# A change to a kernel

A Trainium2 kernel in raw Bass. Each change is traced through the code before it is run; then its result is given, and at the end why.

## The inputs

From the reference program:

~~~python
kernel_name = 'mk_rec_standalone_d1_rec_r8_13c186'
_drawn_inputs = setup_inputs
def setup_inputs(seed: int=0):
    np.random.seed(seed)
    _w = jnp.asarray
    def _rec_inputs():
        import jax
        import jax.numpy as jnp
        _rk = jax.random.key(seed)
        r_x = jax.random.randint(jax.random.fold_in(_rk, 1), (512, 26, 8), 0, 125000, jnp.int32)
        return r_x
    r_x = _rec_inputs()
    def _L0_rec_setup():
        import jax, jax.numpy as jnp
        import numpy as np
        V = 125000
        D = 64
        F = 26
        L = 8
        B = 512
        IN_DIM = F * D
        HIDDENS = (1024, 1024, 512)
        key = jax.random.key(seed)
        ks = jax.random.split(key, 4 + 4 * len(HIDDENS))
        inp = {}
        inp['x'] = jax.random.randint(ks[0], (B, F, L), 0, V, dtype=jnp.int64)
        inp['emb_table'] = jax.random.normal(ks[1], (V, D), dtype=jnp.float32) * 0.01
        ki = 2
        for i, h in enumerate(HIDDENS):
            inp[f'w1_{i}'] = jax.random.normal(ks[ki], (IN_DIM, h), dtype=jnp.float32) * 0.02
            inp[f'b1_{i}'] = jnp.zeros((h,), dtype=jnp.float32)
            inp[f'w2_{i}'] = jax.random.normal(ks[ki + 1], (h, IN_DIM), dtype=jnp.float32) * 0.02
            inp[f'b2_{i}'] = jnp.zeros((IN_DIM,), dtype=jnp.float32)
            ki += 2
        inp['lin_w'] = jax.random.normal(ks[ki], (IN_DIM, 1), dtype=jnp.float32) * 0.02
        inp['lin_b'] = jnp.zeros((1,), dtype=jnp.float32)
        return inp
    _L0_rec_all = _L0_rec_setup()
    _L0_rec_in = {k: v for k, v in _L0_rec_all.items() if k in ('emb_table', 'w1_0', 'b1_0', 'w2_0', 'b2_0', 'w1_1', 'b1_1', 'w2_1', 'b2_1', 'w1_2', 'b1_2', 'w2_2', 'b2_2', 'lin_w', 'lin_b')}
    del _L0_rec_all
    return {'r_x': r_x, 'L0_rec_emb_table': _L0_rec_in['emb_table'], 'L0_rec_w1_0': _L0_rec_in['w1_0'], 'L0_rec_b1_0': _L0_rec_in['b1_0'], 'L0_rec_w2_0': _L0_rec_in['w2_0'], 'L0_rec_b2_0': _L0_rec_in['b2_0'], 'L0_rec_w1_1': _L0_rec_in['w1_1'], 'L0_rec_b1_1': _L0_rec_in['b1_1'], 'L0_rec_w2_1': _L0_rec_in['w2_1'], 'L0_rec_b2_1': _L0_rec_in['b2_1'], 'L0_rec_w1_2': _L0_rec_in['w1_2'], 'L0_rec_b1_2': _L0_rec_in['b1_2'], 'L0_rec_w2_2': _L0_rec_in['w2_2'], 'L0_rec_b2_2': _L0_rec_in['b2_2'], 'L0_rec_lin_w': _L0_rec_in['lin_w'], 'L0_rec_lin_b': _L0_rec_in['lin_b']}
def setup_inputs(seed=0):
    import zlib
    import numpy as np
    out = dict(_drawn_inputs(seed))
    spreads = {'L0_rec_b1_0': (0.0, 0.8),
     'L0_rec_b2_0': (0.0, 0.429),
     'L0_rec_b1_1': (0.0, 0.8),
     'L0_rec_b2_1': (0.0, 0.8),
     'L0_rec_b1_2': (0.0, 2.0),
     'L0_rec_b2_2': (0.0, 2.0)}
    factors = {'L0_rec_emb_table': 8.0,
     'L0_rec_w1_0': 8.0,
     'L0_rec_w2_0': 8.0,
     'L0_rec_w1_1': 8.0,
     'L0_rec_w1_2': 6.874,
     'L0_rec_w2_2': 3.453}
    for name, (base, spread) in spreads.items():
        noise = np.random.default_rng([zlib.crc32(name.encode()), seed]).standard_normal(out[name].shape)
        drawn = base * np.exp(spread * noise) if base else spread * noise
        out[name] = jnp.asarray(drawn.astype(out[name].dtype))
    for name, factor in factors.items():
        out[name] = (out[name] * factor).astype(out[name].dtype)
    return out
~~~

## The kernel

This version passes the check below. Lines that stand in the diff are not repeated here, as marked.

~~~python
from contextlib import ExitStack
import concourse.bass as bass
from concourse import mybir
F32 = mybir.dt.float32
I32 = mybir.dt.int32
ALU = mybir.AluOpType
ACT = mybir.ActivationFunctionType
AX = mybir.AxisListType
P = 128
BATCH, FIELDS, LOOKUPS, DIM = 512, 26, 8, 64
IN_DIM = FIELDS * DIM
HIDDENS = (1024, 1024, 512)
LAYERS = len(HIDDENS)
FC = IN_DIM // P
FPC = P // DIM
HC = [h // P for h in HIDDENS]
QUADS = 4
# ... lines 18 to 34 stand in the diff
        self.first, self.width, self.base, self.chunks = first, width, base, chunks
class Tile:
# ... lines 37 to 47 stand in the diff
        quads = QUADS // self.side
        if quads > 1:
            return [Block(s * QUAD, QUAD, s * QCHUNKS, QCHUNKS) for s in range(quads)]
        return [Block(0, 2 * P, 0, 2), Block(2 * P, QUAD - 2 * P, 2, 1)]
    def rests(self):
        quads = QUADS // self.side
        return [(j, s * QUAD + QCHUNKS * P) for j in range(self.side) for s in range(quads)]
    def order(self, blocks, chunks):
        share = chunks // self.side
        return [(j * share + block.base + i, u) for u, block in enumerate(blocks)
                for j in range(self.side) for i in range(block.chunks)]
    def h_order(self, n):
        return self.order(self.h_blocks(n), HC[n])
# ... lines 61 to 91 stand in the diff
        self.columns = ALL[t].columns
        self.after = 0
def lay_out_chunks():
    chunks, held, at = [], [0] * RING, 0
    index = 0
    for tile in ALL:
        if tile.last:
            at = 0
        for k in range(FC):
            limit = LAST_RING if tile.last else RING
            if at + tile.columns > limit:
                at = 0
            chunk = Chunk(tile.t, k, at, index)
            chunk.after = max(held[at:at + tile.columns])
            for c in range(at, at + tile.columns):
                held[c] = len(chunks) + 1
# ... lines 108 to 151 stand in the diff
        def sem(name):
            return ctx.enter_context(nc.semaphore(name))
# ... lines 154 to 171 stand in the diff
            area = slot - SLOTS
            if area < RING // AREA:
                return rows[:, area * AREA * DIM:area * AREA * DIM + width]
            at = area - RING // AREA
            if at < 2:
                return w2[0][:, at, 0:width]
            at -= 2
            return w2[0][:, 2 + at // 3, at % 3 * 512:at % 3 * 512 + width]
# ... lines 180 to 193 stand in the diff
        bags_turned = sem("bags_turned")
        bags_copied = sem("bags_copied")
        bank_done = sem("bank_done")
        bank_copied = sem("bank_copied")
# ... lines 198 to 204 stand in the diff
        block = ctx.enter_context(nc.Block())
        @block.sync
        def _(sp):
            sp.dma_start(idx_all[:, 0:LOADED_FIRST], idx_d[:, 0:LOADED_FIRST]).then_inc(first_idx_in, 16)
# ... lines 209 to 230 stand in the diff
        @block.gpsimd
# ... lines 232 to 238 stand in the diff
                for g in range(chunk.columns):
                    nc.gpsimd.indirect_dma_start(
                        rows[:, (chunk.begin + g) * DIM:(chunk.begin + g + 1) * DIM], None, table_d,
                        bass.IndirectOffsetOnAxis(ap=idx_all[:, chunk.index + g:chunk.index + g + 1], axis=0),
                    ).then_inc(rows_in[at % LANDINGS], 16)
        @block.vector
        def _(dve):
            def add_rows(t, k):
                at = t * FC + k
                chunk = CHUNKS[at]
                dve.wait_ge(rows_in[at % LANDINGS], landed(at))
                if t and k == 0:
                    dve.wait_ge(bags_turned, bag_units_before(t))
                gathered = rows[:, chunk.begin * DIM:(chunk.begin + chunk.columns) * DIM]
                nc.vector.tensor_reduce(
# ... lines 254 to 333 stand in the diff
                nc.scalar.activation(y[:, 0:m], lin_ps[0:1, 0:m], ACT.Sigmoid,
                                     bias=lin_b[0:1, 0:1]).then_inc(y_ready, 1)
                if not tile.last:
                    act.wait_ge(y_ready, t + 1)
                    act.dma_start(out_d[:, FIRST_ROW[t]:FIRST_ROW[t] + m], y[:, 0:m]).then_inc(stored, 16)
# ... lines 339 to 464 stand in the diff
    import numpy as np
    import concourse.bacc as bacc
    from concourse.bass_utils import run_bass_kernel_spmd
    def given(name):
        return np.ascontiguousarray(inputs["L0_rec_" + name])
    x = np.asarray(inputs["r_x"])
    def by_partition(tile):
        part = x[FIRST_ROW[tile.t]:FIRST_ROW[tile.t] + tile.m]
        part = part.reshape(tile.m, FIELDS, tile.side, tile.lookups).transpose(2, 0, 1, 3)
        return part.reshape(P, FIELDS * tile.lookups)
    idx = np.ascontiguousarray(np.concatenate([by_partition(tile) for tile in ALL], axis=1))
    consts = np.zeros((P, CONSTS), np.float32)
    consts[:, IDENT:IDENT + P] = np.eye(P)
    consts[:, HALVES:HALVES + P // 2] = np.tile(np.eye(P // 2), (2, 1))
    consts[:, QUARTERS:QUARTERS + P // 4] = np.tile(np.eye(P // 4), (4, 1))
    def on_partitions(a):
        return a.reshape(-1, P).T
    params = np.ascontiguousarray(np.concatenate(
        [on_partitions(given(f"b1_{n}")) for n in range(3)] + [on_partitions(given(f"b2_{n}")) for n in range(3)]
        + [on_partitions(given("lin_w"))], axis=1))
    def quads(w):
        rows = w.shape[0]
# ... lines 487 to 493 stand in the diff
        arrays[f"w2_{n}"] = quads(given(f"w2_{n}"))
    nc = bacc.Bacc("TRN2", target_bir_lowering=False, num_devices=1)
# ... lines 496 to 502 stand in the diff
~~~

## The check

Each version is built for the chip and then run in the instruction-level simulator with its race detector on. The run must end, and the outputs must be finite and agree with the reference within bounds. A version can fail by a data race, a semaphore race, a deadlock, NaN or inf, wrong values, a read of memory that it has not written, or a refusal by the build. The simulator fills memory that was never written with NaN and refuses most reads of bytes that still belong to an earlier tile.

## Change 1, to the kernel above

~~~diff
--- before.py
+++ after.py
@@ -18,17 +18,18 @@
 QCHUNKS = FC // QUADS
 REST = P // QUADS
 QUAD = QCHUNKS * P + REST
-TILES = [128, 128, 128, 64, 32, 32]
+TILES = [32, 128, 128, 128, 64, 32]
 LAST = len(TILES) - 1
 FIRST_ROW = [sum(TILES[:t]) for t in range(len(TILES))]
-REDUCED_AFTER = [[1] * 6, [1] * 6, [2] * 6, [2] * 6, [1] * 6, [0] * 6]
-EARLY = [0] + [sum(r) for r in REDUCED_AFTER[:-1]]
-BAG_UNITS = [[4, 4, 4, 1]] * 5 + [[4, 4, 4, 1]]
-RING, LAST_RING = 80, 32
+ASIDE = {(128, 64): [1, 2, 2, 2, 2], (64, 32): [1, 2, 3, 2, 2]}
+REDUCED = {(32, 128): [0, 1, 1, 0], (128, 128): [0, 2, 2, 1], (128, 64): [1, 4, 4, 1], (64, 32): [1, 5, 4, 1]}
+REDUCED_IN = [REDUCED[pair] for pair in zip(TILES, TILES[1:])] + [[0] * 4]
+REDUCED_BEFORE = [0] + [sum(r) for r in REDUCED_IN[:-1]]
+BAG_UNITS = [4, 4, 4, 1]
+RING, LAST_RING = 64, 32
 AREA = 16
 LOADED_FIRST = 2 * FPC * LOOKUPS
-SLOTS = 6
-SLABS = LAYERS * FC
+SLOTS = 7
 HEAD = 2
 class Block:
     def __init__(self, first, width, base, chunks):
@@ -37,11 +38,16 @@
     def __init__(self, t):
         self.t, self.m = t, TILES[t]
         self.side = P // self.m
+        self.small = self.side > 1
         self.lookups = LOOKUPS // self.side
         self.columns = FPC * self.lookups
         self.last = t == LAST
+        self.aside = sum(ASIDE.get((TILES[t - 1], self.m), [])) if t else 0
+        self.bag_units = [1] * FC if self.small else BAG_UNITS
     def h_blocks(self, n):
         share = HIDDENS[n] // self.side
+        if self.small and n == 0:
+            return [Block(0, share, 0, share // P)]
         width = max(P, share // 2)
         return [Block(at, width, at // P, width // P) for at in range(0, share, width)]
     def f_blocks(self):
@@ -61,31 +67,54 @@
     def f_order(self):
         return self.order(self.f_blocks(), FC - 1) + [(FC - 1, len(self.f_blocks()))]
     def bag_order(self):
-        units = BAG_UNITS[self.t]
-        return list(enumerate(u for u, count in enumerate(units) for _ in range(count)))
-    def slabs(self):
-        return [(n, k) for n in range(LAYERS) for k, _ in (self.f_order() if n else self.bag_order())]
-    def h_bankwise(self, n):
-        return {1: 3, 2: 1, 4: 4}[self.side]
-    def f_bankwise(self, n):
-        return HC[n] // 2 if self.side == 4 else 4
+        return list(enumerate(u for u, count in enumerate(self.bag_units) for _ in range(count)))
+    def blocks_of(self, p):
+        return self.f_blocks() if p % 2 else self.h_blocks(p // 2)
+    def order_of(self, p):
+        if p % 2:
+            return self.h_order(p // 2)
+        return self.f_order() if p else self.bag_order()
+    def bankwise(self, p):
+        if p % 2:
+            return HC[p // 2] // 2 if self.side == 4 else 4
+        return {1: 3, 2: 1, 4: 4 if p else 1}[self.side]
+    def head(self, p):
+        return HEAD if p and len(self.blocks_of(p - 1)) > 1 else 0
+    def steps(self, p):
+        count, blocks = len(self.order_of(p)), len(self.blocks_of(p))
+        begin, head, whole = (0 if p else self.aside), self.head(p), count - self.bankwise(p)
+        return ([(at, 0) for at in range(begin, head)]
+                + [(at, s) for at in range(begin, whole) for s in range(1 if at < head else 0, blocks)]
+                + [(at, s) for s in range(blocks) for at in range(max(begin, whole), count) if s or at >= head])
+    def turns_at(self, p):
+        whole = len(self.order_of(p)) - self.bankwise(p)
+        return self.steps(p).index((whole + (self.bankwise(p) - 1) // 2, 1)) if len(self.blocks_of(p)) > 1 else None
+    def aside_at(self, p):
+        counts = [] if self.last or not ALL[self.t + 1].aside else ASIDE[self.m, TILES[self.t + 1]]
+        if not p or not counts or not counts[p - 1]:
+            return {}, {}
+        done, count = sum(counts[:p - 1]), counts[p - 1]
+        begin, end = self.head(p), len(self.steps(p)) - 2
+        if p % 2 == 0:
+            units = [u for _, u in self.order_of(p)]
+            begin = self.steps(p).index((units.index(1), 0))
+        if self.turns_at(p) is not None:
+            end = min(end, self.turns_at(p))
+        turned = {begin + (end - begin) * i // count: done + i for i in range(count)}
+        multiplied = {begin + (end - begin) * (2 * i + 1) // (2 * count) + 1: done + i for i in range(count)}
+        return turned, multiplied
 ALL = [Tile(t) for t in range(len(TILES))]
-def units_before(t, n=0, features=False):
-    at = 0
-    for tile in ALL[:t]:
-        at += sum(len(tile.h_blocks(i)) + len(tile.f_blocks()) + 1 for i in range(LAYERS))
-    tile = ALL[t]
-    at += sum(len(tile.h_blocks(i)) + len(tile.f_blocks()) + 1 for i in range(n))
-    return at + (len(tile.h_blocks(n)) if features else 0)
-def banks_before(t, n=0, features=False):
-    at = 0
-    for tile in ALL[:t]:
-        at += sum(len(tile.h_blocks(i)) + len(tile.f_blocks()) for i in range(LAYERS))
-    tile = ALL[t]
-    at += sum(len(tile.h_blocks(i)) + len(tile.f_blocks()) for i in range(n))
-    return at + (len(tile.h_blocks(n)) if features else 0)
+def units_before(t, p=0):
+    def of(tile, q):
+        return len(tile.blocks_of(q)) + q % 2
+    return sum(of(tile, q) for tile in ALL[:t] for q in range(2 * LAYERS)) + sum(of(ALL[t], q) for q in range(p))
+def features_before(t, n=0):
+    return sum(LAYERS * (len(tile.f_blocks()) + 1) for tile in ALL[:t]) + n * (len(ALL[t].f_blocks()) + 1)
+def banks_before(t, p=0):
+    return (sum(len(tile.blocks_of(q)) for tile in ALL[:t] for q in range(2 * LAYERS))
+            + sum(len(ALL[t].blocks_of(q)) for q in range(p)))
 def bag_units_before(t):
-    return sum(len(BAG_UNITS[i]) for i in range(t))
+    return sum(len(tile.bag_units) for tile in ALL[:t])
 class Chunk:
     def __init__(self, t, k, begin, index):
         self.t, self.k, self.begin, self.index = t, k, begin, index
@@ -108,44 +137,51 @@
             chunks.append(chunk)
             at += tile.columns
             index += tile.columns
-    return chunks
-CHUNKS = lay_out_chunks()
+    return chunks, held
+CHUNKS, HELD = lay_out_chunks()
 COLUMNS = sum(c.columns for c in CHUNKS)
 LANDINGS = 20
 def landed(at):
     return sum(16 * CHUNKS[i].columns for i in range(at % LANDINGS, at + 1, LANDINGS))
-def home(tile, i):
-    if not tile.last or i < FC:
-        return i % SLOTS
-    ring = [at % SLOTS for at in range(FC - SLOTS, FC)]
+def lay_out_slabs():
+    uses = []
+    for tile in ALL:
+        for p in range(2 * LAYERS):
+            order, last = tile.order_of(p), len(tile.blocks_of(p)) - 1
+            multiplied = tile.aside_at(p)[1]
+            for i, (at, s) in enumerate(tile.steps(p)):
+                if p % 2 == 0 and s == last:
+                    uses.append((tile.t, p // 2, order[at][0]))
+                if i in multiplied:
+                    uses.append((tile.t + 1, 0, multiplied[i]))
+    return uses
+USES = lay_out_slabs()
+USE = {use: i for i, use in enumerate(USES)}
+def lay_out_homes():
     areas = [SLOTS + a for a in range(RING // AREA)]
     w2 = SLOTS + len(areas)
-    inner = areas[LAST_RING // AREA:] + ring + areas[:LAST_RING // AREA] + [w2, w2 + 1]
-    if i < 2 * FC:
-        return inner[i - FC]
-    return w2 + 2 + i - 2 * FC
-def loads(t, i):
-    slot = home(ALL[t], i)
-    return (sum(home(ALL[b], at) == slot for b in range(t) for at in range(SLABS))
-            + sum(home(ALL[t], at) == slot for at in range(i + 1)))
-def used_before(t, i):
-    slot = home(ALL[t], i)
-    for b in range(t, -1, -1):
-        for at in reversed(range(i if b == t else SLABS)):
-            if home(ALL[b], at) == slot:
-                return b * SLABS + at + 1
-    return 0
+    inner = USE[LAST, 1, ALL[LAST].f_order()[0][0]]
+    ring = [(inner + i) % SLOTS for i in range(SLOTS)]
+    ends = areas[LAST_RING // AREA:] + ring + areas[:LAST_RING // AREA]
+    ends += [w2 + i for i in range(len(USES) - inner - len(ends))]
+    return [i % SLOTS for i in range(inner)] + ends
+HOMES = lay_out_homes()
+def loads(i):
+    return HOMES[:i + 1].count(HOMES[i])
+def used_before(i):
+    return max([at + 1 for at in range(i) if HOMES[at] == HOMES[i]], default=0)
 IDENT, HALVES, QUARTERS = 0, P, P + P // 2
 CONSTS = P + P // 2 + P // 4
 B1 = [0, HC[0], HC[0] + HC[1]]
 B2 = [sum(HC) + FC * n for n in range(3)]
 LIN_W = sum(HC) + 3 * FC
 PARAMS = LIN_W + FC
+BIAS_ROWS = 2 * LAYERS * QUADS
 def of_block(ap, tile, block):
     return ap.rearrange("p (j c) b -> p c j b", j=tile.side)[:, block.base:block.base + block.chunks]
 def by_side(ap, tile, block):
     return ap[:, 0:block.chunks * P].rearrange("p (i j b) -> p i j b", i=block.chunks, j=tile.side)
-def recommender(nc, idx_d, table_d, consts_d, params_d, lin_b_d, w1_d, w2_d, out_d):
+def recommender(nc, idx_d, table_d, consts_d, params_d, biases_d, lin_b_d, w1_d, w2_d, out_d):
     with ExitStack() as ctx:
         def sb(name, shape, dt=F32):
             return ctx.enter_context(nc.sbuf_tensor(name, shape, dt))
@@ -154,18 +190,23 @@
         idx_all = sb("idx_all", [P, COLUMNS], I32)
         rows = sb("rows", [P, RING * DIM])
         bags = sb("bags", [P, FC, P])
-        feat = sb("feat", [P, FC, P])
+        feats = [sb("feat0", [P, FC, P]), sb("feat1", [P, FC, P // 2])]
         hidden = sb("hidden", [P, max(HC), P])
         by_batch = sb("by_batch", [P, QUADS * QUAD])
-        summed = [sb(f"summed{i}", [P, 512]) for i in range(2)]
         consts = sb("consts", [P, CONSTS])
         params = sb("params", [P, PARAMS])
+        biases = sb("biases", [BIAS_ROWS, QUAD])
         lin_b = sb("lin_b", [1, 1])
         y = sb("y", [1, P])
         slots = [sb(f"slot{i}", [P, max(HIDDENS)]) for i in range(SLOTS)]
         w2 = [sb(f"w2_{n}_sb", [P, HC[n], IN_DIM]) for n in range(3)]
         ident = consts[:, IDENT:IDENT + P]
         sums = {2: consts[:, HALVES:HALVES + P // 2], 4: consts[:, QUARTERS:QUARTERS + P // 4]}
+        places = []
+        for tile in ALL:
+            places.append(1 - places[-1] if tile.aside else 0)
+        def feat_of(tile):
+            return feats[places[tile.t]][:, :, 0:tile.m]
         def slab_at(slot, width):
             if slot < SLOTS:
                 return slots[slot][:, 0:width]
@@ -180,14 +221,18 @@
         def bank(name):
             return ctx.enter_context(nc.psum_tensor(name, [P, 512], F32))
         acc = [bank(f"acc{i}") for i in range(QUADS)]
+        first_acc = bank("first_acc")
         turned = [bank(f"turned{i}") for i in range(2)]
         lin_ps = bank("lin_ps")
+        def sum_of(tile, p, s):
+            return first_acc if tile.small and p == 0 else acc[s]
+        def bag_bank(tile, u):
+            return lin_ps if u < tile.aside else turned[u % 2]
         first_idx_in = sem("first_idx_in")
         idx_in = sem("idx_in")
         small_in = sem("small_in")
         w2_in = [sem(f"w2_{n}_in") for n in range(3)]
-        homes = sorted({home(tile, i) for tile in ALL for i in range(SLABS)})
-        slab_in = {slot: sem(f"slab_in{slot}") for slot in homes}
+        slab_in = {slot: sem(f"slab_in{slot}") for slot in sorted(set(HOMES))}
         slabs_used = sem("slabs_used")
         rows_in = [sem(f"rows_in{i}") for i in range(LANDINGS)]
         rows_added = sem("rows_added")
@@ -198,7 +243,6 @@
         unit_turned = sem("unit_turned")
         unit_added = sem("unit_added")
         unit_ready = sem("unit_ready")
-        residual_ready = sem("residual_ready")
         lin_done = sem("lin_done")
         y_ready = sem("y_ready")
         stored = sem("stored")
@@ -209,22 +253,18 @@
             sp.dma_start(idx_all[:, LOADED_FIRST:], idx_d[:, LOADED_FIRST:]).then_inc(idx_in, 16)
             sp.dma_start(consts[:, :], consts_d).then_inc(small_in, 16)
             sp.dma_start(params[:, :], params_d).then_inc(small_in, 16)
+            sp.dma_start(biases[:, :], biases_d).then_inc(small_in, 16)
             sp.dma_start(lin_b[:, :], lin_b_d).then_inc(small_in, 16)
-            def load(tile, i):
-                n, k = tile.slabs()[i]
-                slot = home(tile, i)
-                before = used_before(tile.t, i)
+            for i, (t, n, k) in enumerate(USES):
+                slot, before = HOMES[i], used_before(i)
                 if before:
                     sp.wait_ge(slabs_used, before)
                 if SLOTS <= slot < SLOTS + RING // AREA:
-                    early = slot - SLOTS >= LAST_RING // AREA
-                    sp.wait_ge(rows_added, LAST * FC if early else len(TILES) * FC)
+                    area = (slot - SLOTS) * AREA
+                    sp.wait_ge(rows_added, max(HELD[area:area + AREA]))
                 elif slot >= SLOTS + RING // AREA and not before:
-                    sp.wait_ge(bank_done, banks_before(LAST, 1))
+                    sp.wait_ge(bank_done, banks_before(LAST, 2))
                 sp.dma_start(slab_at(slot, HIDDENS[n]), w1_d[n][k * P:(k + 1) * P, :]).then_inc(slab_in[slot], 16)
-            for tile in ALL:
-                for i in range(SLABS):
-                    load(tile, i)
             sp.wait_ge(y_ready, len(TILES))
             sp.dma_start(out_d[:, FIRST_ROW[LAST]:BATCH], y[:, 0:TILES[LAST]]).then_inc(stored, 16)
             sp.wait_ge(stored, 16 * len(TILES))
@@ -232,7 +272,7 @@
         def _(pool):
             pool.wait_ge(first_idx_in, 16)
             for at, chunk in enumerate(CHUNKS):
-                if chunk.index == LOADED_FIRST:
+                if chunk.index <= LOADED_FIRST < chunk.index + chunk.columns:
                     pool.wait_ge(idx_in, 16)
                 if chunk.after:
                     pool.wait_ge(rows_added, chunk.after)
@@ -254,80 +294,85 @@
                     bags[:, k, :].rearrange("p (f d) -> p f d", f=FPC),
                     gathered.rearrange("p (f l d) -> p f d l", f=FPC, d=DIM),
                     AX.X, ALU.add).then_inc(rows_added, 1)
-            def add(unit, u, out, turned_ap, other):
-                dve.wait_ge(unit_turned, unit + 1)
-                if u >= 2:
-                    dve.wait_ge(unit_ready, unit - 1)
-                nc.vector.tensor_tensor(out, turned_ap, other, ALU.add).then_inc(unit_added, 1)
-            dve.wait_ge(small_in, 48)
+            def add_features(u, features, turned_ap):
+                dve.wait_ge(unit_turned, u + 1)
+                nc.vector.tensor_tensor(features, turned_ap, features, ALU.add).then_inc(unit_added, 1)
             for tile in ALL:
-                t, m = tile.t, tile.m
-                for k in range(EARLY[t], FC):
+                t, m, feat = tile.t, tile.m, feat_of(tile)
+                for k in range(REDUCED_BEFORE[t], FC):
                     add_rows(t, k)
                 done = 0
-                for n in range(LAYERS):
-                    blocks = tile.h_blocks(n)
-                    bias = params[:, B1[n]:B1[n] + HC[n]].unsqueeze(2).to_broadcast([P, HC[n], m])
-                    first = units_before(t, n)
-                    for s, b in enumerate(blocks):
-                        add(first + s, first + s, by_side(summed[(first + s) % 2], tile, b),
-                            by_side(turned[(first + s) % 2], tile, b), of_block(bias, tile, b))
-                    dve.wait_ge(bank_done, banks_before(t, n, True))
-                    nc.vector.tensor_tensor(feat[:, :, 0:m], feat[:, :, 0:m],
-                                            params[:, B2[n]:B2[n] + FC].unsqueeze(2).to_broadcast([P, FC, m]),
-                                            ALU.add).then_inc(residual_ready, 1)
-                    for _ in range(REDUCED_AFTER[t][2 * n]):
+                for n in range(LAYERS + 1):
+                    for _ in range(REDUCED_IN[t][n]):
                         add_rows(t + 1, done)
                         done += 1
-                    dve.wait_ge(residual_ready, t * LAYERS + n + 1)
-                    blocks = tile.f_blocks()
-                    first = units_before(t, n, True)
-                    for s, b in enumerate(blocks):
-                        add(first + s, first + s, by_side(summed[(first + s) % 2], tile, b),
-                            by_side(turned[(first + s) % 2], tile, b), of_block(feat[:, 0:FC - 1, 0:m], tile, b))
-                    u = first + len(blocks)
-                    add(u, u, summed[u % 2][:, 0:m], turned[u % 2][:, 0:m], feat[:, FC - 1, 0:m])
-                    for _ in range(REDUCED_AFTER[t][2 * n + 1]):
-                        add_rows(t + 1, done)
-                        done += 1
+                    if n < LAYERS:
+                        u = units_before(t, 2 * n + 1)
+                        for b in tile.f_blocks():
+                            add_features(u, of_block(feat[:, 0:FC - 1], tile, b), by_side(turned[u % 2], tile, b))
+                            u += 1
+                        add_features(u, feat[:, FC - 1], turned[u % 2][:, 0:m])
         @block.scalar
         def _(act):
             for n in range(LAYERS):
                 act.dma_start(w2[n][:, :, :], w2_d[n].rearrange("(k p) n -> p k n", p=P)).then_inc(w2_in[n], 16)
             def copy_bags(tile, u):
-                begin, count = sum(BAG_UNITS[tile.t][:u]), BAG_UNITS[tile.t][u]
-                unit = bag_units_before(tile.t) + u
-                act.wait_ge(bags_turned, unit + 1)
-                nc.scalar.activation(feat[:, begin:begin + count, 0:tile.m],
-                                     turned[unit % 2][:, 0:count * tile.m].rearrange("p (k b) -> p k b", k=count),
+                begin, count = sum(tile.bag_units[:u]), tile.bag_units[u]
+                act.wait_ge(bags_turned, bag_units_before(tile.t) + u + 1)
+                nc.scalar.activation(feat_of(tile)[:, begin:begin + count],
+                                     bag_bank(tile, u)[:, 0:count * tile.m].rearrange("p (k b) -> p k b", k=count),
                                      ACT.Copy).then_inc(bags_copied, 1)
-            def copy_bank(bank_index, s, b):
-                act.wait_ge(bank_done, bank_index + 1)
-                nc.scalar.activation(by_batch[:, b.first:b.first + b.width], acc[s][:, 0:b.width],
+            def copy_bank(tile, p, s):
+                b = tile.blocks_of(p)[s]
+                act.wait_ge(bank_done, banks_before(tile.t, p) + s + 1)
+                nc.scalar.activation(by_batch[:, b.first:b.first + b.width], sum_of(tile, p, s)[:, 0:b.width],
                                      ACT.Copy).then_inc(bank_copied, 1)
-            def rectify(unit, out, source):
-                act.wait_ge(unit_added, unit + 1)
-                nc.scalar.activation(out, source, ACT.Relu).then_inc(unit_ready, 1)
-            def product(tile, blocks, first_bank, first_unit, target, copy_first):
-                for s in range(len(blocks) + 1):
-                    if copy_first and s < len(blocks):
-                        copy_bank(first_bank + s, s, blocks[s])
-                    if s:
-                        u = first_unit + s - 1
-                        rectify(u, of_block(target, tile, blocks[s - 1]), by_side(summed[u % 2], tile, blocks[s - 1]))
-                    if not copy_first and s < len(blocks):
-                        copy_bank(first_bank + s, s, blocks[s])
+            def rectify_hidden(tile, n, s):
+                b, u = tile.h_blocks(n)[s], units_before(tile.t, 2 * n) + s
+                act.wait_ge(unit_turned, u + 1)
+                if tile.small:
+                    last = nc.scalar.activation(of_block(hidden[:, 0:HC[n], 0:tile.m], tile, b),
+                                                by_side(turned[u % 2], tile, b), ACT.Relu)
+                else:
+                    for i in range(b.chunks):
+                        at = B1[n] + b.base + i
+                        last = nc.scalar.activation(hidden[:, b.base + i, :], turned[u % 2][:, i * P:(i + 1) * P],
+                                                    ACT.Relu, bias=params[:, at:at + 1])
+                last.then_inc(unit_ready, 1)
+            def rectify_features(tile, n, s):
+                feat, blocks = feat_of(tile), tile.f_blocks()
+                act.wait_ge(unit_added, features_before(tile.t, n) + s + 1)
+                if tile.small and s < len(blocks):
+                    features = of_block(feat[:, 0:FC - 1], tile, blocks[s])
+                    last = nc.scalar.activation(features, features, ACT.Relu)
+                elif tile.small:
+                    last = nc.scalar.activation(feat[:, FC - 1], feat[:, FC - 1], ACT.Relu)
+                else:
+                    for k in range(blocks[s].base, blocks[s].base + blocks[s].chunks) if s < len(blocks) else [FC - 1]:
+                        last = nc.scalar.activation(feat[:, k], feat[:, k], ACT.Relu,
+                                                    bias=params[:, B2[n] + k:B2[n] + k + 1])
+                last.then_inc(unit_ready, 1)
+            act.wait_ge(small_in, 64)
             for tile in ALL:
                 t, m = tile.t, tile.m
-                for u in range(len(BAG_UNITS[t])):
+                for u in range(tile.aside, len(tile.bag_units)):
                     copy_bags(tile, u)
-                for n in range(LAYERS):
-                    product(tile, tile.h_blocks(n), banks_before(t, n), units_before(t, n), hidden[:, 0:HC[n], 0:m],
-                            False)
-                    product(tile, tile.f_blocks(), banks_before(t, n, True), units_before(t, n, True),
-                            feat[:, 0:FC - 1, 0:m], tile.last and n == LAYERS - 1)
-                    u = units_before(t, n, True) + len(tile.f_blocks())
-                    rectify(u, feat[:, FC - 1, 0:m], summed[u % 2][:, 0:m])
+                for p in range(2 * LAYERS):
+                    n, blocks = p // 2, tile.blocks_of(p)
+                    for k in sorted(tile.aside_at(p)[0].values()):
+                        copy_bags(ALL[t + 1], k)
+                    copy_first = tile.last and p == 2 * LAYERS - 1
+                    for s in range(len(blocks) + 1):
+                        if copy_first and s < len(blocks):
+                            copy_bank(tile, p, s)
+                        if s and p % 2:
+                            rectify_features(tile, n, s - 1)
+                        elif s:
+                            rectify_hidden(tile, n, s - 1)
+                        if not copy_first and s < len(blocks):
+                            copy_bank(tile, p, s)
+                    if p % 2:
+                        rectify_features(tile, n, len(blocks))
                 if t:
                     act.wait_ge(stored, 16 * t)
                 act.wait_ge(lin_done, t + 1)
@@ -339,126 +384,153 @@
         @block.tensor
         def _(pe):
             def turn_bags(tile, u):
-                begin, count = sum(BAG_UNITS[tile.t][:u]), BAG_UNITS[tile.t][u]
-                unit, m = bag_units_before(tile.t) + u, tile.m
+                begin, count, m = sum(tile.bag_units[:u]), tile.bag_units[u], tile.m
+                unit = bag_units_before(tile.t) + u
                 pe.wait_ge(rows_added, tile.t * FC + begin + count)
                 if u >= 2:
                     pe.wait_ge(bags_copied, unit - 1)
                 for i in range(count):
-                    out, bag = turned[unit % 2][:, i * m:(i + 1) * m], bags[:, begin + i, :]
-                    if tile.side == 1:
+                    out, bag = bag_bank(tile, u)[:, i * m:(i + 1) * m], bags[:, begin + i, :]
+                    if tile.small:
+                        last = nc.tensor.matmul(out, bag, sums[tile.side], start=True, stop=True)
+                    else:
                         last = nc.tensor.transpose(out, bag, ident)
-                    else:
-                        last = nc.tensor.matmul(out, bag, sums[tile.side], start=True, stop=True)
                 last.then_inc(bags_turned, 1)
-            def turn(tile, u, bank_index, b):
-                pe.wait_ge(bank_copied, bank_index + 1)
+            def turn(tile, p, s):
+                b, u = tile.blocks_of(p)[s], units_before(tile.t, p) + s
+                pe.wait_ge(bank_copied, banks_before(tile.t, p) + s + 1)
                 if u >= 2:
-                    pe.wait_ge(unit_added, u - 1)
+                    pe.wait_ge(unit_ready, u - 1)
                 for i in range(b.chunks):
                     at = b.first + i * P
                     last = nc.tensor.transpose(turned[u % 2][:, i * P:(i + 1) * P], by_batch[:, at:at + P], ident)
                 last.then_inc(unit_turned, 1)
-            def turn_rest(tile, n):
-                m = tile.m
-                u = units_before(tile.t, n, True) + len(tile.f_blocks())
-                pe.wait_ge(unit_added, u - 1)
+            def turn_rest(tile, p):
+                m, u = tile.m, units_before(tile.t, p) + len(tile.blocks_of(p))
+                pe.wait_ge(unit_ready, u - 1)
                 for q, (j, rest) in enumerate(tile.rests()):
                     last = nc.tensor.matmul(turned[u % 2][q * REST:(q + 1) * REST, 0:m], by_batch[:, rest:rest + REST],
                                             ident[:, j * m:(j + 1) * m], start=True, stop=True)
                 last.then_inc(unit_turned, 1)
-            def product(tile, n, order, source, before_unit, blocks, share, first_bank, first_unit, slab, bankwise,
-                        head, last_turn):
-                t, m = tile.t, tile.m
-                def weights_at(at):
-                    if slab is None:
-                        return w2[n][:, order[at][0], :]
-                    return slab_at(home(tile, slab + at), HIDDENS[n])
+            def add_bias(tile, p, s):
+                n, b, m = p // 2, tile.blocks_of(p)[s], tile.m
+                quad = QUAD if p % 2 else HIDDENS[n] // QUADS
+                for j in range(tile.side):
+                    at = j * QUADS // tile.side * quad + b.first
+                    for column in range(0, b.width, quad):
+                        row = (0 if p % 2 else LAYERS * QUADS) + n * QUADS + (at + column) // quad
+                        width, first = min(b.width, quad), (at + column) % quad
+                        last = nc.tensor.matmul(sum_of(tile, p, s)[j * m:(j + 1) * m, column:column + width],
+                                                ident[0:BIAS_ROWS, row:row + 1].to_broadcast([BIAS_ROWS, m]),
+                                                biases[:, first:first + width], start=column == 0, stop=False)
+                return last
+            def first_step(tile, k, stop):
+                use, share = USE[tile.t, 0, k], HIDDENS[0] // tile.side
+                slab = slab_at(HOMES[use], HIDDENS[0])
+                pe.wait_ge(bags_copied, bag_units_before(tile.t) + k + 1)
+                pe.wait_ge(slab_in[HOMES[use]], 16 * loads(use))
+                for j in range(tile.side):
+                    last = nc.tensor.matmul(first_acc[j * tile.m:(j + 1) * tile.m, 0:share], feat_of(tile)[:, k],
+                                            slab[:, j * share:(j + 1) * share], start=False, stop=stop)
+                return last
+            def product(tile, p):
+                t, m, n, side = tile.t, tile.m, p // 2, tile.side
+                order, blocks, steps = tile.order_of(p), tile.blocks_of(p), tile.steps(p)
+                head, turns_at = tile.head(p), tile.turns_at(p)
+                turned_at, multiplied_at = tile.aside_at(p)
+                source = hidden[:, :, 0:m] if p % 2 else feat_of(tile)
+                share = (IN_DIM if p % 2 else HIDDENS[n]) // side
+                before, ends = len(blocks) - 1, len(order) - 1
                 def arrive(at):
-                    before_unit(order[at][1], at == 0 or order[at][1] != order[at - 1][1])
-                    if slab is not None:
-                        pe.wait_ge(slab_in[home(tile, slab + at)], 16 * loads(t, slab + at))
+                    k, unit = order[at]
+                    if at == 0 or unit != order[at - 1][1]:
+                        if p == 0:
+                            if tile.last or unit == 0:
+                                turn_bags(tile, unit)
+                            if not tile.last and unit + 1 < len(tile.bag_units):
+                                turn_bags(tile, unit + 1)
+                            pe.wait_ge(bags_copied, bag_units_before(t) + unit + 1)
+                        else:
+                            if p % 2 == 0 and unit == 1:
+                                turn_rest(tile, p - 1)
+                            pe.wait_ge(unit_ready, units_before(t, p - 1) + unit + 1)
+                    if p % 2 == 0:
+                        use = USE[t, n, k]
+                        pe.wait_ge(slab_in[HOMES[use]], 16 * loads(use))
                 def step(at, s):
-                    for j in range(tile.side):
+                    k = order[at][0]
+                    weights = w2[n][:, k, :] if p % 2 else slab_at(HOMES[USE[t, n, k]], HIDDENS[n])
+                    for j in range(side):
                         column = j * share + blocks[s].first
-                        last = nc.tensor.matmul(acc[s][j * m:(j + 1) * m, 0:blocks[s].width],
-                                                source[:, order[at][0], 0:m],
-                                                weights_at(at)[:, column:column + blocks[s].width],
-                                                start=at == 0, stop=at == len(order) - 1)
-                        if slab is None and at == s == j == 0:
+                        last = nc.tensor.matmul(acc[s][j * m:(j + 1) * m, 0:blocks[s].width], source[:, k],
+                                                weights[:, column:column + blocks[s].width],
+                                                start=at == 0 and not tile.small, stop=at == ends)
+                        if p % 2 and at == s == j == 0 and not tile.small:
                             last.then_inc(slabs_used, 1)
                     return last
-                whole = len(order) - bankwise
-                for at in range(head):
-                    arrive(at)
-                    last = step(at, 0)
-                    if slab is not None and len(blocks) == 1:
+                if tile.small and head:
+                    begun = add_bias(tile, p, 0)
+                    if p % 2:
+                        begun.then_inc(slabs_used, 1)
+                for i, (at, s) in enumerate(steps):
+                    if i == head:
+                        if p:
+                            turn(tile, p - 1, len(tile.blocks_of(p - 1)) - 1)
+                        if tile.small:
+                            for later in range(1 if head else 0, len(blocks)):
+                                begun = add_bias(tile, p, later)
+                                if p % 2 and later == 0:
+                                    begun.then_inc(slabs_used, 1)
+                    if s == 0:
+                        arrive(at)
+                    last = step(at, s)
+                    if at == ends:
+                        last.then_inc(bank_done, 1)
+                    elif p % 2 == 0 and s == before:
                         last.then_inc(slabs_used, 1)
-                if last_turn:
-                    last_turn()
-                for at in range(whole):
-                    if at >= head:
-                        arrive(at)
-                    for s in range(0 if at >= head else 1, len(blocks)):
-                        last = step(at, s)
-                    if slab is not None and (at >= head or len(blocks) > 1):
-                        last.then_inc(slabs_used, 1)
-                for s in range(len(blocks)):
-                    for at in range(whole, len(order)):
-                        if s == 0 and at >= head:
-                            arrive(at)
-                        if s or at >= head:
-                            last = step(at, s)
-                        if at == len(order) - 1:
-                            last.then_inc(bank_done, 1)
-                        elif slab is not None and s == len(blocks) - 1:
-                            last.then_inc(slabs_used, 1)
-                        if s and at - whole == (bankwise - 1) // 2:
-                            turn(tile, first_unit + s - 1, first_bank + s - 1, blocks[s - 1])
-                s = len(blocks) - 1
-                return lambda: turn(tile, first_unit + s, first_bank + s, blocks[s])
-            pe.wait_ge(small_in, 48)
+                    if i in multiplied_at:
+                        first_step(ALL[t + 1], multiplied_at[i], False).then_inc(slabs_used, 1)
+                    if i in turned_at:
+                        turn_aside(ALL[t + 1], turned_at[i])
+                    if i == turns_at:
+                        turn(tile, p, 0)
+                    elif turns_at is not None and s > 1 and at - (len(order) - tile.bankwise(p)) == (
+                            tile.bankwise(p) - 1) // 2:
+                        turn(tile, p, s - 1)
+            def turn_aside(tile, k):
+                if k == 0:
+                    pe.wait_ge(y_ready, tile.t - 1)
+                    add_bias(tile, 0, 0)
+                turn_bags(tile, k)
+            def first_product(tile):
+                if not tile.aside:
+                    add_bias(tile, 0, 0)
+                for k in range(tile.aside, FC):
+                    if k in (tile.aside, FC - 1):
+                        turn_bags(tile, k)
+                    if k + 1 < FC - 1:
+                        turn_bags(tile, k + 1)
+                    last = first_step(tile, k, k == FC - 1)
+                    last.then_inc(*((slabs_used, 1) if k < FC - 1 else (bank_done, 1)))
+            pe.wait_ge(small_in, 64)
             for n in range(LAYERS):
                 pe.wait_ge(w2_in[n], 16)
             for tile in ALL:
                 t, m = tile.t, tile.m
-                def bags_first(u, new):
-                    if new:
-                        if tile.last or u == 0:
-                            turn_bags(tile, u)
-                        if not tile.last and u + 1 < len(BAG_UNITS[t]):
-                            turn_bags(tile, u + 1)
-                        pe.wait_ge(bags_copied, bag_units_before(t) + u + 1)
-                def hidden_first(n):
-                    def before_unit(u, new):
-                        if new:
-                            pe.wait_ge(unit_ready, units_before(t, n) + u + 1)
-                    return before_unit
-                def features_first(n):
-                    def before_unit(u, new):
-                        if new and u == 1:
-                            turn_rest(tile, n)
-                        if new:
-                            pe.wait_ge(unit_ready, units_before(t, n, True) + u + 1)
-                    return before_unit
-                last_turn = None
-                for n in range(LAYERS):
-                    blocks = tile.h_blocks(n)
-                    last_turn = product(tile, n, tile.f_order() if n else tile.bag_order(), feat,
-                                        features_first(n - 1) if n else bags_first, blocks, HIDDENS[n] // tile.side,
-                                        banks_before(t, n), units_before(t, n), n * FC, tile.h_bankwise(n),
-                                        HEAD if n else 0, last_turn)
-                    last_turn = product(tile, n, tile.h_order(n), hidden, hidden_first(n), tile.f_blocks(),
-                                        IN_DIM // tile.side, banks_before(t, n, True), units_before(t, n, True), None,
-                                        tile.f_bankwise(n), HEAD if len(blocks) > 1 else 0, last_turn)
-                before_unit, seen = features_first(LAYERS - 1), None
-                last_turn()
+                for p in range(2 * LAYERS):
+                    if tile.small and p == 0:
+                        first_product(tile)
+                    else:
+                        product(tile, p)
+                blocks = tile.f_blocks()
+                turn(tile, 2 * LAYERS - 1, len(blocks) - 1)
                 if t:
                     pe.wait_ge(y_ready, t)
                 for at, (k, unit) in enumerate(tile.f_order()):
-                    before_unit(unit, unit != seen)
-                    seen = unit
-                    last = nc.tensor.matmul(lin_ps[0:1, 0:m], params[:, LIN_W + k:LIN_W + k + 1], feat[:, k, 0:m],
+                    if unit == 1 and tile.f_order()[at - 1][1] == 0:
+                        turn_rest(tile, 2 * LAYERS - 1)
+                    pe.wait_ge(unit_ready, units_before(t, 2 * LAYERS - 1) + unit + 1)
+                    last = nc.tensor.matmul(lin_ps[0:1, 0:m], params[:, LIN_W + k:LIN_W + k + 1], feat_of(tile)[:, k],
                                             start=at == 0, stop=at == FC - 1)
                 last.then_inc(lin_done, 1)
 def kernel(**inputs):
@@ -487,7 +559,12 @@
         whole = w[:, :QUADS * QCHUNKS * P].reshape(rows, QUADS, QCHUNKS * P)
         rest = w[:, QUADS * QCHUNKS * P:].reshape(rows, QUADS, REST)
         return np.ascontiguousarray(np.concatenate([whole, rest], axis=2).reshape(rows, IN_DIM))
-    arrays = {"idx": idx, "table": given("emb_table"), "consts_in": consts, "params_in": params,
+    biases = np.zeros((BIAS_ROWS, QUAD), np.float32)
+    for n in range(3):
+        biases[n * QUADS:(n + 1) * QUADS] = quads(given(f"b2_{n}").reshape(1, IN_DIM)).reshape(QUADS, QUAD)
+        row = (LAYERS + n) * QUADS
+        biases[row:row + QUADS, 0:HIDDENS[n] // QUADS] = given(f"b1_{n}").reshape(QUADS, HIDDENS[n] // QUADS)
+    arrays = {"idx": idx, "table": given("emb_table"), "consts_in": consts, "params_in": params, "biases_in": biases,
               "lin_b_in": given("lin_b").reshape(1, 1)}
     for n in range(3):
         arrays[f"w1_{n}"] = given(f"w1_{n}")
@@ -496,7 +573,7 @@
     d = {name: nc.dram_tensor(name, a.shape, mybir.dt.from_np(a.dtype), kind="ExternalInput").ap()
          for name, a in arrays.items()}
     out = nc.dram_tensor("out", (1, BATCH), F32, kind="ExternalOutput").ap()
-    recommender(nc, d["idx"], d["table"], d["consts_in"], d["params_in"], d["lin_b_in"],
+    recommender(nc, d["idx"], d["table"], d["consts_in"], d["params_in"], d["biases_in"], d["lin_b_in"],
                 [d[f"w1_{n}"] for n in range(3)], [d[f"w2_{n}"] for n in range(3)], out)
     r = run_bass_kernel_spmd(nc, [arrays], core_ids=[0])
     return r.results[0]["out"].reshape(BATCH, 1)
~~~

### Trace

1. Hunks in order.
   - Constants: `TILES` becomes [32,128,128,128,64,32]; `RING` 64, `SLOTS` 7; `ASIDE` and `REDUCED` tables.
   - `Tile`: small tiles get 13 bag units and one block for hidden product 0; `steps`, `turns_at` and `aside_at` are new.
   - Counters are indexed by product p (0..5). Slabs are laid out by `USES`, `HOMES`.
   - Memory: `feats`, `biases`, PSUM `first_acc`; `summed` and `residual_ready` go.
   - SP: loads follow `USES`; `small_in` reaches 64.
   - DVE: adds in place into feat. ACT: adds bias inside Relu for large tiles.
   - PE: `add_bias`, `first_step`, `turn_aside`, `first_product`. Host: packs `biases`.

2. Space, in bytes per partition: idx 832*4=3328, rows 16384, bags 6656, feats 6656+3328, hidden 4096, by_batch 6656, consts 896, params 288, biases 1664, lin_b 4, y 512, slots 28672, w2 20*1664*4=133120. The sum is 212260. The Trainium skill's SBUF page gives about 208 KiB usable, so about 500 remain. PSUM is 4+1+2+1 = 8 banks. Both fit.

3. Bias matmul. Tile m=64, n=0: `quad`=256, columns 0 and 256, rows 12+2j and 13+2j; only column 0 has `start=True`. Does the second column lose or add stale data? The PSUM page says first_mm clears the bank's bits on the written quadrants, and a later write overwrites where clear. Different j occupy different quadrants. For n=1, m=32, block first=128: `at`=256j+128, row 16+j, first=128. For f blocks at m=32: (0,256) and (256,160) inside quad 416. All agree with the host packing, whose b2 passes through the same `quads` as w2. Later steps use start false for small tiles, so they accumulate.

4. Who loads the inputs? `biases`, consts, params and lin_b give 64; PE and ACT wait for 64. DVE drops its wait, but its new code reads only rows, turned and feat. Closed.

5. Removed DVE wait on `bank_done`: can `add_features` overwrite feat while PE reads it in product 2n? It waits `unit_turned` for a turn in product 2n+1, issued on PE after product 2n; the Trainium skill's TensorE page has matmuls complete in program order. The feat values came from ACT, and PE had already waited `bags_copied` or `unit_ready` before that turn. Ordered.

6. `turned` reuse: `turn` waits `unit_ready` ≥ u-1, so unit u-2 is through ACT; for feature units ACT itself waited `unit_added`, so the DVE read is over. Increments are in unit order on ACT. For a large tile only the last chunk's Relu increments; ScalarE is strict FIFO. Bag use of these banks starts after the linear product waited for every unit and ends before `turn(tile,0,..)`.

7. Aside bags all use the single bank `lin_ps`, but `turn_bags` only waits for unit-2 copied. Can bag k+1 overwrite bag k during its copy? This needs `first_step(k)`, which waits `bags_copied` through k, to stand between. Indices for tile 3:
   - p=1: 32 steps, turns_at 21, turned {2}, multiplied {12}.
   - p=2: begin 6, end 24, turned {6,15}, multiplied {11,20}; p=4 the same.
   - p=3: turned {2,11}, multiplied {7,17}.
   - p=5: 16 steps, turns_at 5, turned {2,3}, multiplied {3,5}. At i=3 the loop tests `multiplied_at` before `turned_at`, so k=7 is consumed before k=8 is turned.

   Tile 4:
   - p=1: turned {0}, multiplied {7}.
   - p=2 and p=4: 26 steps, begin 12, end 24, turned {12,18}, multiplied {16,22}.
   - p=3: turned {2,5,9}, multiplied {4,8,12}.
   - p=5: turned {2,3}, multiplied {3,5}.

   Every pair alternates.

8. `lin_ps` against the sigmoid: the first aside bag waits `y_ready` ≥ tile.t-1. Tile 5 waits 4, which is tiles 0..3; tile 4 waits 3. The linear product later starts after the final `first_step` waited for the copy. `first_acc` for tile 5 is begun in tile 4, p=1, i=0, after `turn(tile,0,0)` waited its `bank_copied`. No conflict.

9. Feat placement: places are 0,0,0,0,1,0. Tile 4 uses the 64-wide buffer with m=64. Tile 5 writes feats0 only after its own bag is turned, which PE issues after tile 3's linear reads.

10. Deadlock by rows. Tile 3 needs rows 1,3,5,7,9 in p=1..5; DVE has done 1 before features 0, 5 before features 1, 9 before features 2. Tile 4 needs 1,3,6,8,10; DVE gives 1,6,10. For p=2, DVE must first finish the rest unit; `turn_rest` is issued in `arrive` at the first unit-1 chunk, and the first aside turn follows that step (i=6 and i=12). ACT copies aside bags before `copy_bank(p,0)`, and all aside turns precede turns_at. No cycle.

11. `acc` reuse: the head writes only acc[0], already copied because `turn(p-1,0)` ran; others follow the turn at `i == head`. The two-step head is zero when the previous product has one block.

12. Slab order: `USES` appends the ordinary slab, then the aside one; PE increments in that order. The final slab of an even product is deferred to the next product's first matmul or `add_bias`. Could an aside use fall on the final step and swap them? The even maxima are 20 and 22 in 26 steps, so no. At tile 3, p=2, i=20 the aside slab precedes chunk 10 in both lists; at most four slabs are ahead, within 7 slots.

13. Last-tile homes: 26 uses from `inner`; 2 areas + 7 slots + 2 areas = 11, leaving 15 in w2[0]. Uses 11 and 12 are 1024 wide in rows 0,1; the other 13 are 512 wide and reach row 2+12//3=6, below 8. They wait for product 1 of the last tile. Row areas wait `max(HELD[...])`: area 0 for 77, area 1 for 78.

14. Gather ring: at four columns at most 16 chunks coexist, below 20 landings. Index 32 falls at tile 0's chunk 8, where `idx_in` is awaited. After tile 0 ends at 52, a 16-column chunk returns to 0 and waits through `chunk.after`.

15. First product: tile 4 turns 9 and 10, then 11 after 9 is copied, then 12; tile 5 turns 10, 11, 12. Bias per chunk for large tiles uses natural-order params, as feat chunks do.

16. No fault was found. The riskiest access is consecutive aside turns into `lin_ps`, closed by `pe.wait_ge(bags_copied, bag_units_before(tile.t) + k + 1)` in `first_step` and the alternating indices. The forecast is a pass, with residual risk in the tight space sum and the elided lines.

Verdict before the run: it passes the check (chance of passing: 88 in 100).

### Result

The version passed the check. It also gave the right result on a Trainium2 chip.

## Why change 1 passed

A near version failed with a data race:

~~~text
PsumBankConflict: PSUM bank conflict (core 0): Activation READ(lin_ps) and the earlier PE WRITE(lin_ps) both use PSUM bank 7, partitions 0-31, and nothing orders them: the earlier instruction is PE instruction #1202 and engine Activation is only synchronized with PE instructions through #1200.
Prior Instruction I-5708 :  PE Matmult wait:S[bags_copied]>=32 out=[dt.float32@lin_ps_set:[[512, 128], [1, 64]]] in=[dt.float32@consts_set+128:[[224, 128], [1, 64]], dt.float32@bags_set+1024:[[1664, 128], [1, 128]]] start_tensor_calc=True stop_tensor_calc=True tile_size=(128, 128) tile_position=(0, 0)  update:S[bags_turned]++1
[cut]
~~~

From that version to this one:

~~~diff
--- before.py
+++ after.py
@@ -489,8 +489,8 @@
                     elif p % 2 == 0 and s == before:
                         last.then_inc(slabs_used, 1)
+                    if i in multiplied_at:
+                        first_step(ALL[t + 1], multiplied_at[i], False).then_inc(slabs_used, 1)
                     if i in turned_at:
                         turn_aside(ALL[t + 1], turned_at[i])
-                    if i in multiplied_at:
-                        first_step(ALL[t + 1], multiplied_at[i], False).then_inc(slabs_used, 1)
                     if i == turns_at:
                         turn(tile, p, 0)
~~~

All aside bags share one bank: `bag_bank` returns `lin_ps` for `u < tile.aside`. `turn_bags` waits only `bags_copied` ≥ `unit - 1`, which covers the copy two units back, not the previous one.

The tightest place is tile 3, p=5: `turned` is {2: 7, 3: 8} and `multiplied` is {3: 7, 5: 8}, so both fall on i=3. `bag_units_before(4)` is 13+4+4+4 = 25. Turning bag 8 (unit 33) therefore waits for 32, which leaves the copy of bag 7 (unit 32) unordered. The message fits: `wait:S[bags_copied]>=32`, `bags_set+1024` (8·128), output 64 wide, `lin_ps` in bank 7. That the Activation read is the copy of bag 7 is likely; its instruction is cut.

In this version `first_step` for bag 7 stands first, and its `pe.wait_ge(bags_copied, bag_units_before(tile.t) + k + 1)` waits for 33 before PE writes bag 8. Tile 4, p=5 has the same meeting at i=3, with bags 8 and 9.

The deciding rule, that two engines may not touch one bank and quadrant unordered, comes from the Trainium skill's PSUM page and the message. The near version on the chip: not run.

The trace in hindsight. The forecast was right. Step 7 decided it: it asked whether bag k+1 could overwrite bag k in `lin_ps` during its copy, computed every turned and multiplied index, and found the one kind of meeting, i=3 in p=5, where "the loop tests `multiplied_at` before `turned_at`". Those indices recount correctly, as do 212260 bytes with about 500 left, the 26 final uses with 15 in `w2[0]`, and the `rows_added` waits for 77 and 78.

The result settles the tight space sum of step 2 and the residual doubt of step 16 about the left-out lines.

To carry over. When software-pipelined work shares a single PSUM bank under a wait written for two banks, compute the step indices of producer and consumer and check the order of the calls wherever both fall on one step.
